# A change to a kernel

A Trainium2 kernel in raw Bass. Each change is traced through the code before it is run; then its result is given, and at the end why.

## The inputs

From the reference program:

~~~python
kernel_name = 'mk_lm_tower_d1_tok_ids512_r4_483175'
~~~

The reference program's inputs, by name, type and shape:

~~~text
x: int32 [2, 1024]
L0_tok_emb_table: float32 [125, 128]
L0_tok_conv_w: float32 [128, 4, 2]
L0_attn_Wq: float32 [512, 128]
L0_attn_Wk: float32 [512, 128]
L0_attn_Wv: float32 [512, 128]
L0_attn_Wo: float32 [128, 512]
L0_ffn_ln_g: float32 [128]
L0_ffn_ln_b: float32 [128]
L0_ffn_attn_w: float32 [128, 128]
L0_ffn_attn_b: float32 [128]
L0_ffn_gate_w: float32 [8, 128]
L0_ffn_fc1_w: float32 [8, 512, 128]
L0_ffn_fc1_b: float32 [8, 512]
L0_ffn_fc2_w: float32 [8, 128, 512]
L0_ffn_fc2_b: float32 [8, 128]
L0_ffn_next_w: float32 [128, 128]
L0_ffn_next_b: float32 [128]
~~~

## The kernel

This version passes the check below. Parts that the changes do not touch are left out, as marked.

~~~python
from contextlib import ExitStack
import concourse.bass as bass
from concourse import mybir
F32 = mybir.dt.float32
F32R = mybir.dt.float32r
I32 = mybir.dt.int32
ALU = mybir.AluOpType
ACT = mybir.ActivationFunctionType
AX = mybir.AxisListType
C = 128
B, S = 2, 1024
HEADS, D = 8, 64
PAIRS = HEADS // 2
STEPS = B * PAIRS
CHUNK = 128
NCH = B * S // CHUNK
KCH = S // CHUNK
GROUP = 4
NG = NCH // GROUP
E, HID = 8, 512
HC = HID // 128
DUOS = B * E // 2
TAPS = 2
EPS = 1e-5
SCALE = float(D) ** -0.5
BANK = 512
SLOTS = 3
UNITS = 2 * KCH
PARTS = KCH
TILES = KCH
CONV_BANK = (0, 1, 6, 7)
MAXES = [(v, qc, keys) for v in range(STEPS) for qc in range(KCH) for keys in range(2)]
AHEAD = 12
ROW_COUNT = 16 * 2 * GROUP
WARM_START = 24
VOCAB_ROWS = 128
EARLY_EXPERTS, LATE_EXPERTS = range(4), range(4, E)
LATE_FEATURES = ("features",)
PROLOGUE = ([("k", 0), ("q", 0)] + [("max", *m) for m in MAXES[:6]] + [LATE_FEATURES]
            + [("max", *m) for m in MAXES[6:AHEAD]])
VALUES_BEHIND = {("q", 0): (0, 1), ("max", *MAXES[2]): (2, 3, 4, 5), ("max", *MAXES[5]): (6, 7),
                 ("max", *MAXES[7]): (8, 9, 10, 11), ("max", *MAXES[10]): (12, 13, 14, 15)}
EXP_TABLE_BEHIND = ("max", *MAXES[6])
FFN_ITEMS = {(STEPS - 1, 0): [("wo",)], (STEPS - 1, 3): [("nt",)], (STEPS - 1, 5): [("xa",)], (STEPS - 1, 6): [("last den", 0)]}
PREFILLED = (2, 4, 6)
UNFILLED = ((0, 2, 0), (STEPS - 1, 4, 0), (STEPS - 1, 4, 1))
def units_of(s, part):
    return [(s, 2 * (part % 4) + i, part // 4) for i in range(2)]
def beside_values(s, part):
    items = []
    if part == 0 and s + 1 < STEPS:
        items += [("k", s + 1), ("q", s + 1)]
    if part == 3 and s > 0:
        items.append(("den", s - 1))
    return items + FFN_ITEMS.get((s, part), [])
def part_items(s, part):
    maxes = [("max", *m) for m in MAXES[AHEAD + 2 * (s * PARTS + part):][:2]]
    items = maxes[:1]
    items += [("exp", *u) for u in units_of(s, part)] + maxes[1:]
    beside = beside_values(s, part)
    items += beside
    if part % 4 < 3:
        items.append(("fill", *units_of(s, part + 1)[0]))
    if s > 0 or part > 0:
        items += [("pv", *u) for u in units_of(*divmod(s * PARTS + part - 1, PARTS))]
    if part == 0 and s > 0:
        items.append(("o", s - 1, 1))
    if part == 4:
        items += [("o", s, 0)] * (s + 1 < STEPS) + [("inv", s - 1)] * (s > 0)
    if s == STEPS - 1 and part in (1, 2, 3):
        items.append(("norms", part))
    return items
def step_items(s):
    items = [item for part in range(PARTS) for item in part_items(s, part)]
    if s == STEPS - 1:
        items += [("join",)] + [("pv", *u) for u in units_of(s, PARTS - 1)] + [("hidden",), ("last den", 1)]
    return items
NO_SLOT = ("join", "hidden", "pv", "o", "inv", "norms", "fill")
def numbered(items, first):
    n = first
    for item in items:
        if item[0] in NO_SLOT:
            yield item, None
        else:
            yield item, n
            n += 1
STEP_ITEMS = [step_items(s) for s in range(STEPS)]
FIRST = [len(PROLOGUE)]
for items_of_step in STEP_ITEMS:
    FIRST.append(FIRST[-1] + len([i for i in items_of_step if i[0] not in NO_SLOT]))
ALL_ITEMS = PROLOGUE + [i for items_of_step in STEP_ITEMS for i in items_of_step if i[0] not in NO_SLOT]
FIRST_SLOT, LATE_SLOT, SUMS_SLOT = ((FIRST[-1] - 3 + i) % SLOTS for i in range(3))
def unit(s, kc, half):
    return s * UNITS + half * KCH + kc
WHOLE_SLOT = ("exp", "max", "k", "q")
FILLED = [item[1:] for n, item in enumerate(ALL_ITEMS)
          if item[0] == "exp" and item[2] in PREFILLED and item[1:] not in UNFILLED and ALL_ITEMS[n - SLOTS][0] in WHOLE_SLOT]
def filled_up_to(turn):
    return len([u for u in FILLED if 2 * u[0] + u[2] <= turn])
def tile_added(s, kc):
    return s // 2 * (KCH - 1) + (kc - 1 if kc > 1 else kc + 1)
def sums_made(s, half):
    return s // 2 * (KCH - 1) + (KCH - 3 if (s, half) == (STEPS - 1, 1) else KCH - 1)
def build(nc, x, tables, w_in, wo_in, small_in, next_b, fc_in, out):
    VOCAB = VOCAB_ROWS
    with ExitStack() as ctx:
        def sem(name):
            return ctx.enter_context(nc.semaphore(name))
        def sb(name, shape, dt=F32, scope=ctx):
            return scope.enter_context(nc.sbuf_tensor(name, shape, dt))
        slots = [ctx.enter_context(nc.psum_tensor(f"slot{i}", [128, 2 * BANK], F32)) for i in range(SLOTS)]
        acc_o = ctx.enter_context(nc.psum_tensor("acc_o", [128, 2 * BANK], F32))
        def bank(k):
            t = slots[k // 2] if k < 2 * SLOTS else acc_o
            return t[:, (k % 2) * BANK:(k % 2 + 1) * BANK]
# ... lines 116 to 130 left out
        residual = sb("residual", [128, NCH, C])
        attn_out = sb("attn_out", [128, STEPS, S])
        v_all = sb("v_all", [128, STEPS, KCH, 2 * D])
# ... lines 134 to 138 left out
        with ExitStack() as att:
# ... lines 140 to 143 left out
            inv_flat = sb("inv_flat", [128, 2 * S // 128], F32, att)
            inv_sb = sb("inv_sb", [128, S], F32, att)
            def operands(p, scope):
                return [sb(f"{name}{p}", [128, S], F32R, scope) for name in ("q_round", "q_rest", "k_round", "k_rest", "max_rows_of")]
            probs = [sb(f"probs{i}", [128, 2, BANK], F32, att) for i in range(TILES)]
            half_maxes = sb("half_maxes", [128, 2, KCH, 2], F32, att)
            maxes = sb("maxes", [128, 2, KCH], F32R, att)
            max_planes = [sb(f"max_plane{i}", [128, 2 * BANK], F32, att) for i in range(2)]
            minus_rows = sb("minus_rows", [128, CHUNK], F32R, att)
            odd_operands = operands(1, att)
            with ExitStack() as early:
                xR = sb("xR", [C, B * S], F32R, early)
                xL = sb("xL", [C, B * S], F32R, early)
                q_round, q_rest, k_round, k_rest, max_rows_of = zip(operands(0, early), odd_operands)
                wR = sb("wR", [C, 2, PAIRS, 2 * D], F32R, early)
                wL = sb("wL", [C, 2, PAIRS, 2 * D], F32R, early)
            fc_late = sb("fc_late", [128, E - len(EARLY_EXPERTS), 2, HC, C], F32, att)
# ... lines 161 to 173 left out
        PAD = 2 * NCH * C
# ... lines 175 to 180 left out
        def expert(e):
            return fc_early[:, e] if e in EARLY_EXPERTS else fc_late[:, e - LATE_EXPERTS[0]]
# ... lines 183 to 195 left out
        v_filled, v_sb = sem("v_filled"), sem("v_sb")
# ... lines 197 to 201 left out
        exped = sem("exped")
        rounded = sem("rounded")
        split = sem("split")
        maxed = sem("maxed")
        max_joined = sem("max_joined")
        rows_loaded = sem("rows_loaded")
        rows_stored, plane_loaded, filled_in = sem("rows_stored"), sem("plane_loaded"), sem("filled_in")
        summed = [[sem(f"summed_{p}_{half}") for half in ("low", "high")] for p in ("even", "odd")]
        den_copied = sem("den_copied")
        o_copied = sem("o_copied")
# ... lines 212 to 217 left out
        h1_made = sem("h1_made")
# ... lines 219 to 224 left out
        wo_filled, nt_filled, xa_filled = sem("wo_filled"), sem("nt_filled"), sem("xa_filled")
# ... lines 226 to 228 left out
        def release(item):
            kind = item[0]
            if kind == "exp":
                return exped, unit(*item[1:]) + 1
            if kind in "qk":
                return split, 2 * item[1] + (1 if kind == "k" else 2)
            if kind == "max":
                return maxed, MAXES.index(item[1:]) + 1
            if kind == "features":
                return x_rest, NG
            if kind == "wo":
                return h1_made, 2
            if kind == "nt":
                return normT_made, 1
            if kind == "xa":
                return xa_made, 2
            return (inverted, STEPS + item[1]) if kind == "last den" else (den_copied, item[1] + 1)
        def head_rows(h):
            return slice(h * D, (h + 1) * D)
        last_pair = sums[STEPS % 2][0]
        duo_slots, late_slot = (slots[FIRST_SLOT], slots[SUMS_SLOT]), slots[LATE_SLOT]
        rows_dram = nc.dram_tensor("rows_scratch", [2, 2, BANK], F32, kind="Internal").ap()
        inv_dram = nc.dram_tensor("inv_scratch", [128, 2 * S // 128], F32, kind="Internal").ap()
        out_d = out.rearrange("b (j e p) c -> b j p e c", e=2, p=CHUNK)
        block = ctx.enter_context(nc.Block())
        @block.sync
        def _(sp):
# ... lines 256 to 274 left out
            def max_rows(v, half):
# ... lines 276 to 284 left out
                    for h in range(2):
                        sp.dma_start(max_rows_of[v % 2][h * D:h * D + 1, qc * CHUNK:(qc + 1) * CHUNK].bitcast(F32),
                                     maxes[:, h, qc:qc + 1].bitcast(F32)).then_inc(rows_loaded, 16)
                sp.wait_ge(rows_loaded, ROW_COUNT * (i + 1))
                if i > 1:
                    sp.wait_ge(plane_loaded, 16 * (i - 1))
                sp.dma_start(rows_dram[half], max_rows_of[v % 2][0:128:D, half * BANK:(half + 1) * BANK].bitcast(F32)).then_inc(rows_stored, 16)
                sp.wait_ge(rows_stored, 16 * i + 16)
                if i > 1:
                    sp.wait_ge(filled_in, filled_up_to(i - 2))
                sp.dma_start(max_planes[half][:, :], rows_dram[half:half + 1].rearrange("a h n -> a (h n)").partition_broadcast(128)
                             .rearrange("p a n -> p (a n)")).then_inc(plane_loaded, 16)
            def load_experts(which, loaded):
                for e in which:
                    sp.dma_start(expert(e), fc_in[e]).then_inc(loaded, 16)
# ... lines 300 to 302 left out
            for s in range(STEPS):
# ... lines 304 to 310 left out
                if s in (PAIRS, PAIRS + 1):
                    load_experts(early[s % PAIRS * 2:][:2], fc_loaded[0])
                elif s == STEPS - 2:
                    sp.wait_ge(split, 2 * STEPS)
                    load_experts(late[:2], fc_loaded[1])
            load_experts(late[2:], fc_loaded[1])
            for d in range(DUOS):
# ... lines 318 to 325 left out
        def _(pe):
# ... lines 327 to 345 left out
            def x_to_features(g, to):
                for j in range(GROUP):
                    last = pe.transpose(to[:, j * CHUNK:(j + 1) * CHUNK], x1[:, g * GROUP + j, :], ident[:, :])
                return last
# ... lines 350 to 364 left out
            def prep_item(item, slot):
                kind = item[0]
                if kind != "features":
                    v = item[1]
                    p = v % 2
                if kind in "qk":
                    w = "qk".index(kind)
                    for half in range(2):
                        if v == 0 and kind == "k":
                            pe.wait_ge(x_rest, half + 1)
                        cols = slice(v // PAIRS * S + half * BANK, v // PAIRS * S + (half + 1) * BANK)
                        for i, (ws, xs) in enumerate(((wR, xR), (wL, xR), (wR, xL))):
                            last = pe.matmul(slot[:, half * BANK:(half + 1) * BANK], ws[:, w, v % PAIRS, :], xs[:, cols],
                                             start=(i == 0), stop=(i == 2))
                elif kind == "features":
                    pe.wait_ge(x_late_normed, 1)
                    for g in range(NG // B, NG):
                        last = x_to_features(g, slot[:, g % (NG // B) * BANK:(g % (NG // B) + 1) * BANK])
                else:
                    _, _, qc, half = item
                    if qc == 0 and half == 0:
                        pe.wait_ge(rounded, 2 * v + 2)
                    for h in range(2):
                        last = pe.matmul(slot[:, h * BANK:(h + 1) * BANK],
                                         q_round[p][head_rows(h), qc * CHUNK:(qc + 1) * CHUNK],
                                         k_round[p][head_rows(h), half * BANK:(half + 1) * BANK], start=True, stop=True)
                last.then_inc(filled, 1)
            def wo_half(b, half, slot):
                for j in range(half * GROUP, (half + 1) * GROUP):
                    for r in range(PAIRS):
                        last = pe.matmul(slot[:, j * C:(j + 1) * C], attn_out[:, b * PAIRS + r, j * CHUNK:(j + 1) * CHUNK],
                                         woT[:, r, :], start=(r == 0), stop=(r == PAIRS - 1))
                return last
            def norm_transposed(b, slot):
                pe.wait_ge(n2_made, KCH * (b + 1))
                for j in range(KCH):
                    last = pe.transpose(slot[:, j * CHUNK:(j + 1) * CHUNK], normed2[:, j, :], ident[:, :])
                return last
# ... lines 403 to 412 left out
            def ffn_item(item, slot):
                kind = item[0]
                if kind == "wo":
                    pe.wait_ge(normalised, PAIRS)
                    pe.wait_ge(wo_loaded, 16)
                    wo_half(0, 0, slot)
                    last = wo_half(0, 1, slot)
                elif kind == "nt":
                    last = norm_transposed(0, slot)
                else:
# ... lines 423 to 425 left out
                last.then_inc(filled, 1)
            def scores(item, slot):
                _, s, kc, half = item
                p, keys, cols = s % 2, slice(kc * CHUNK, (kc + 1) * CHUNK), slice(half * BANK, (half + 1) * BANK)
                if kc == 0 and half == 0:
                    pe.wait_ge(split, 2 * s + 2)
                terms = [(k_round[p], q_round[p]), (k_round[p], q_rest[p]), (k_rest[p], q_round[p])]
                ahead = item[1:] in FILLED
                if not ahead:
                    terms.append((minus_rows, max_rows_of[p]))
                for i, (ks, qs) in enumerate(terms):
                    if i == 3 and kc == 0:
                        pe.wait_ge(rows_loaded, ROW_COUNT * (2 * s + half + 1))
                    for h in range(2):
                        stationary = ks[head_rows(h), :] if i == 3 else ks[head_rows(h), keys]
                        last = pe.matmul(slot[:, h * BANK:(h + 1) * BANK], stationary, qs[head_rows(h), cols],
                                         start=(i == 0 and not ahead), stop=(i == len(terms) - 1), skip_group_check=ahead)
                last.then_inc(filled, 1)
            def weigh_values(item):
                _, s, kc, half = item
                cols = slice(half * BANK, (half + 1) * BANK)
                pe.wait_ge(exped, unit(s, kc, half) + 1)
                if kc == 0 and s > 0:
                    pe.wait_ge(o_copied, 2 * s - 1 + half)
                for h in range(2):
                    last = pe.matmul(acc_o[head_rows(h), cols], v_all[:, s, kc, head_rows(h)],
                                     probs[unit(s, kc, half) % TILES][:, h, :], start=(kc == 0), stop=(kc == KCH - 1))
                last.then_inc(pv_done, 1)
            def denominators(s, slot):
                for half in range(2):
                    pe.wait_ge(summed[s % 2][half], sums_made(s, half))
                for half in range(2):
                    for h in range(2):
                        quad = 32 * (2 * h + half)
                        last = pe.matmul(slot[quad:quad + 32, 0:BANK], ones[:, 0:32], sums[s % 2][half][:, h, :], start=True, stop=True)
                last.then_inc(filled, 1)
# ... lines 462 to 473 left out
            def hidden(d):
                if d == 0:
                    for loaded, experts in zip(fc_loaded, (EARLY_EXPERTS, LATE_EXPERTS)):
                        pe.wait_ge(loaded, 16 * len(experts))
                    pe.wait_ge(*release(ALL_ITEMS[-3]))
                    pe.wait_ge(xa_made, 2)
                elif d == 1:
                    pe.wait_ge(inverted, STEPS + 1)
# ... lines 482 to 519 left out
            for s in range(STEPS):
                for item, n in numbered(STEP_ITEMS[s], FIRST[s]):
# ... lines 522 to 524 left out
                        hidden(0)
                    if n is None:
                        continue
                    slot = slots[n % SLOTS]
                    if item[0] == "exp" and item[1:] in FILLED:
                        pe.wait_ge(filled_in, FILLED.index(item[1:]) + 1)
                    else:
                        pe.wait_ge(*release(ALL_ITEMS[n - SLOTS]))
                    if item[0] == "exp":
                        scores(item, slot)
                    elif item[0] == "den":
# ... lines 536 to 541 left out
                        prep_item(item, slot)
            def late_wo(half):
                pe.wait_ge(last_normalised, half + 1)
                wo_half(1, half, late_slot).then_inc(wo_filled, 1)
            pe.wait_ge(*release(ALL_ITEMS[-2]))
            pe.wait_ge(normalised, STEPS - 1)
            late_wo(0)
            second(0)
# ... lines 550 to 568 left out
        def _(act):
# ... lines 570 to 578 left out
            def x_round(g, source):
                act.copy(xR[:, g * BANK:(g + 1) * BANK], source).then_inc(x_rounded, 1)
# ... lines 581 to 595 left out
                act.wait_ge(xt_filled, g + 1)
                x_round(g, bank(CONV_BANK[g]))
            def act_item(item, n):
                kind, slot = item[0], slots[n % SLOTS]
                if kind == "exp":
                    _, s, kc, half = item
                    u = unit(s, kc, half)
                    act.wait_ge(filled, n + 1)
                    if u >= TILES:
                        act.wait_ge(pv_done, u - TILES + 1)
                        before = (u - TILES) // UNITS
                        act.wait_ge(summed[before % 2][1 - half], tile_added(before, kc))
                    act.activation(probs[u % TILES][:, :, :].rearrange("p h n -> p (h n)"), slot[:, :],
                                   ACT.Exp, scale=SCALE).then_inc(exped, 1)
                elif kind == "features":
                    act.wait_ge(filled, n + 1)
                    for g in range(NG // B, NG):
                        x_round(g, slot[:, g % (NG // B) * BANK:(g % (NG // B) + 1) * BANK])
                elif kind in "qk":
                    act.wait_ge(filled, n + 1)
                    act.copy((q_round if kind == "q" else k_round)[item[1] % 2][:, :], slot[:, :]).then_inc(rounded, 1)
                elif kind == "den":
                    act.wait_ge(filled, n + 1)
                    if item[1] > 0:
                        act.wait_ge(den_spread, 16 * item[1])
                    act.copy(den_sb[:, :], slot[:, 0:BANK]).then_inc(den_copied, 1)
                elif kind == "nt":
                    act.wait_ge(filled, n + 1)
                    norm_t(0, slot)
                elif kind == "xa":
                    act.wait_ge(filled, n + 1)
                    for half in range(2):
                        xa_copy(0, half, slot)
            def ln_sqrt(b):
                act.wait_ge(ln_aggr, KCH * (b + 1))
                act.activation(std[:, 0, :], mv[:, :, 1], ACT.Sqrt, bias=eps[:, 0:1]).then_inc(ln_std, 1)
                act.activation(std[:, 1, :], mv[:, :, 1], ACT.Sqrt, scale=1.0 + EPS,
                               bias=eps_squared[:, 0:1]).then_inc(ln_std, 1)
# ... lines 634 to 644 left out
            def value_copy(t):
                b, kc = divmod(t, KCH)
                act.wait_ge(v_filled, t + 1)
                act.copy(v_all[:, b * PAIRS:(b + 1) * PAIRS, kc, :],
                         bank(6 + t % 2).rearrange("p (r d) -> p r d", r=PAIRS)).then_inc(v_sb, 1)
            def fill(unit_item):
                _, s, kc, half = unit_item
                n = ALL_ITEMS.index(("exp", s, kc, half))
                act.wait_ge(*release(ALL_ITEMS[n - SLOTS]))
                act.wait_ge(plane_loaded, 16 * (2 * s + half) + 16)
                act.activation(slots[n % SLOTS][:, :], max_planes[half][:, :], ACT.Copy, scale=-1.0).then_inc(filled_in, 1)
            def o_copy(s, half):
                cols = slice(half * BANK, (half + 1) * BANK)
                if s == 0 and half == 0:
                    act.wait_ge(residual_made, NG)
                act.wait_ge(pv_done, unit(s, KCH - 1, half) + 1)
                act.copy(attn_out[:, s, cols], acc_o[:, cols]).then_inc(o_copied, 1)
            for n, item in enumerate(PROLOGUE):
                act_item(item, n)
                if n == 1:
# ... lines 665 to 669 left out
                    value_copy(t)
            for s in range(STEPS):
                for item, n in numbered(STEP_ITEMS[s], FIRST[s]):
                    if item[0] == "fill" and item[1:] in FILLED:
                        fill(item)
                    elif item[0] == "o":
                        o_copy(item[1], item[2])
                    elif item == ("norms", 1):
                        ln_sqrt(0)
# ... lines 679 to 700 left out
            def late_norm_t():
                act.wait_ge(nt_filled, 1)
                norm_t(1, late_slot)
# ... lines 704 to 723 left out
        def _(dve):
# ... lines 725 to 753 left out
            def x_rests(g, source):
                dve.wait_ge(x_rounded, g + 1)
                dve.tensor_tensor(xL[:, g * BANK:(g + 1) * BANK], source,
                                  xR[:, g * BANK:(g + 1) * BANK].bitcast(F32), ALU.subtract).then_inc(x_rest, 1)
            def weight_rests(w):
                dve.wait_ge(weights_sb, 2 - w)
                dve.tensor_tensor(wL[:, w, :, :], raw_w[:, w],
                                  wR[:, w, :, :].bitcast(F32), ALU.subtract).then_inc(w_rest, 1)
            def dve_item(item, n):
                kind, slot = item[0], slots[n % SLOTS]
                if kind == "features":
                    for g in range(NG // B, NG):
                        x_rests(g, slot[:, g % (NG // B) * BANK:(g % (NG // B) + 1) * BANK])
                elif kind in "qk":
                    v = item[1]
                    whole, rest = (q_round, q_rest) if kind == "q" else (k_round, k_rest)
                    dve.wait_ge(rounded, 2 * v + (1 if kind == "k" else 2))
                    dve.tensor_tensor(rest[v % 2][:, :], slot[:, :], whole[v % 2][:, :].bitcast(F32),
                                      ALU.subtract).then_inc(split, 1)
                elif kind == "max":
                    _, v, qc, keys = item
                    dve.wait_ge(filled, n + 1)
# ... lines 776 to 784 left out
                        dve.reduce_max(maxes[:, :, own], half_maxes[:, :, own, :], AX.X).then_inc(max_joined, 1)
                elif kind == "wo":
                    dve.wait_ge(filled, n + 1)
                    for half in range(2):
                        add_and_stats(0, half, slot)
                elif kind == "last den":
                    half = item[1]
                    cols = slice(half * BANK, (half + 1) * BANK)
                    dve.wait_ge(filled, n + 1)
                    dve.reciprocal(attn_out[:, STEPS - 1, cols], slot[:, 0:BANK]).then_inc(inverted, 1)
                    dve.wait_ge(inverted, STEPS + half)
                    dve.wait_ge(pv_done, unit(STEPS - 1, KCH - 1, half) + 1)
                    dve.tensor_tensor(attn_out[:, STEPS - 1, cols], acc_o[:, cols], attn_out[:, STEPS - 1, cols],
                                      ALU.mult).then_inc(last_normalised, 1)
            def join_last_pair():
                dve.wait_ge(den_copied, STEPS - 1)
                dve.wait_ge(exped, unit(STEPS - 1, KCH - 1, 1) + 1)
                dve.tensor_tensor(last_pair[:, :, :], probs[KCH - 2][:, :, :], probs[KCH - 1][:, :, :], ALU.add).then_inc(joined, 1)
            def invert(s):
                dve.wait_ge(den_spread, s * 16 + 16)
                dve.reciprocal(inv_flat[:, :], den_flat[:, :]).then_inc(inverted, 1)
            def add_and_stats(b, half, slot):
                own = range(half * GROUP, (half + 1) * GROUP)
                chunks = slice(b * KCH + half * GROUP, b * KCH + (half + 1) * GROUP)
                if b == 0 and half == 0:
                    dve.wait_ge(residual_made, NG)
                if b == 1 and half == 0:
                    dve.wait_ge(n1_made, KCH)
                dve.tensor_tensor(residual[:, chunks, :], slot[:, half * BANK:(half + 1) * BANK]
                                  .rearrange("p (t c) -> p t c", c=C), residual[:, chunks, :], ALU.add).then_inc(h1_made, 1)
                dve.wait_ge(h1_made, 2 * b + half + 1)
                for j in own:
                    dve.bn_stats(stats[:, j, :], residual[:, b * KCH + j, :]).then_inc(ln_stats, 1)
                for j in own:
                    dve.wait_ge(ln_stats, b * KCH + j + 1)
                    dve.bn_aggr(mv[:, j, :], stats[:, j, :]).then_inc(ln_aggr, 1)
# ... lines 821 to 871 left out
            def z_bias(d):
                dve.wait_ge(z_filled, d + 1)
                if d >= 2:
                    dve.wait_ge(z_made, d - 1)
                dve.tensor_tensor(z_pre[d % 2],
                                  acc_o[:, (d % 2) * BANK + 2 * CHUNK:(d % 2 + 1) * BANK].rearrange("p (e c) -> p e c", e=2),
                                  next_b_row[:, :].unsqueeze(1).broadcast_to([128, 2, C]), ALU.add).then_inc(z_biased, 1)
            def late_add_and_stats(half):
                dve.wait_ge(wo_filled, half + 1)
                add_and_stats(1, half, late_slot)
            late_add_and_stats(0)
            y_bias(0)
            z_bias(0)
# ... lines 885 to 969 left out
_OUT = ((2, 1024, 128), "float32")
# ... lines 971 to 992 left out
def kernel(**inputs):
# ... lines 994 to 998 left out
    for name, a in laid_out(inputs).items():
        arrays[f"in_{name}"] = a
        args.append(nc.dram_tensor(f"in_{name}", a.shape, mybir.dt.from_np(a.dtype), kind="ExternalInput").ap())
    args.append(nc.dram_tensor("out_h", _OUT[0], mybir.dt.from_np(np.dtype(_OUT[1])), kind="ExternalOutput").ap())
# ... lines 1003 to 1006 left out
~~~

## The check

Each version is built for the chip and then run in the instruction-level simulator with its race detector on. The run must end, and the outputs must be finite and agree with the reference within bounds. A version can fail by a data race, a semaphore race, a deadlock, NaN or inf, wrong values, a read of memory that it has not written, or a refusal by the build. The simulator fills memory that was never written with NaN and refuses most reads of bytes that still belong to an earlier tile.

## Change 1, to the kernel above

~~~diff
--- before.py
+++ after.py
@@ -30,7 +30,7 @@
 TILES = KCH
 CONV_BANK = (0, 1, 6, 7)
 MAXES = [(v, qc, keys) for v in range(STEPS) for qc in range(KCH) for keys in range(2)]
-AHEAD = 12
+AHEAD = 10
 ROW_COUNT = 16 * 2 * GROUP
 WARM_START = 24
 VOCAB_ROWS = 128
@@ -39,28 +39,26 @@
 PROLOGUE = ([("k", 0), ("q", 0)] + [("max", *m) for m in MAXES[:6]] + [LATE_FEATURES]
             + [("max", *m) for m in MAXES[6:AHEAD]])
 VALUES_BEHIND = {("q", 0): (0, 1), ("max", *MAXES[2]): (2, 3, 4, 5), ("max", *MAXES[5]): (6, 7),
-                 ("max", *MAXES[7]): (8, 9, 10, 11), ("max", *MAXES[10]): (12, 13, 14, 15)}
+                 ("max", *MAXES[7]): (8, 9, 10, 11), ("max", *MAXES[9]): (12, 13, 14, 15)}
 EXP_TABLE_BEHIND = ("max", *MAXES[6])
-FFN_ITEMS = {(STEPS - 1, 0): [("wo",)], (STEPS - 1, 3): [("nt",)], (STEPS - 1, 5): [("xa",)], (STEPS - 1, 6): [("last den", 0)]}
-PREFILLED = (2, 4, 6)
-UNFILLED = ((0, 2, 0), (STEPS - 1, 4, 0), (STEPS - 1, 4, 1))
+FFN_ITEMS = {(STEPS - 1, 0): [("wo", 1)], (STEPS - 1, 3): [("nt",)], (STEPS - 1, 5): [("xa",)], (STEPS - 1, 6): [("last den", 0)]}
+def chunk_of(kc):
+    return kc // 2 + kc % 2 * (KCH // 2)
 def units_of(s, part):
     return [(s, 2 * (part % 4) + i, part // 4) for i in range(2)]
-def beside_values(s, part):
-    items = []
-    if part == 0 and s + 1 < STEPS:
-        items += [("k", s + 1), ("q", s + 1)]
+def side_item(s, part):
+    if s == STEPS - 1 and part == 0:
+        return [("wo", 0)]
+    if s + 1 < STEPS and part in (0, 1, 2, 4):
+        return [{0: ("k", s + 1, 0), 1: ("k", s + 1, 1), 2: ("q", s + 1, 0), 4: ("q", s + 1, 1)}[part]]
+    return []
+def part_items(s, part):
+    maxes = [("max", *m) for m in MAXES[AHEAD + 2 * (s * PARTS + part):][:2]]
+    items = maxes[:1] + side_item(s, part)
+    items += [("exp", *u) for u in units_of(s, part)] + maxes[1:]
     if part == 3 and s > 0:
         items.append(("den", s - 1))
-    return items + FFN_ITEMS.get((s, part), [])
-def part_items(s, part):
-    maxes = [("max", *m) for m in MAXES[AHEAD + 2 * (s * PARTS + part):][:2]]
-    items = maxes[:1]
-    items += [("exp", *u) for u in units_of(s, part)] + maxes[1:]
-    beside = beside_values(s, part)
-    items += beside
-    if part % 4 < 3:
-        items.append(("fill", *units_of(s, part + 1)[0]))
+    items += FFN_ITEMS.get((s, part), [])
     if s > 0 or part > 0:
         items += [("pv", *u) for u in units_of(*divmod(s * PARTS + part - 1, PARTS))]
     if part == 0 and s > 0:
@@ -75,7 +73,7 @@
     if s == STEPS - 1:
         items += [("join",)] + [("pv", *u) for u in units_of(s, PARTS - 1)] + [("hidden",), ("last den", 1)]
     return items
-NO_SLOT = ("join", "hidden", "pv", "o", "inv", "norms", "fill")
+NO_SLOT = ("join", "hidden", "pv", "o", "inv", "norms")
 def numbered(items, first):
     n = first
     for item in items:
@@ -89,14 +87,18 @@
 for items_of_step in STEP_ITEMS:
     FIRST.append(FIRST[-1] + len([i for i in items_of_step if i[0] not in NO_SLOT]))
 ALL_ITEMS = PROLOGUE + [i for items_of_step in STEP_ITEMS for i in items_of_step if i[0] not in NO_SLOT]
-FIRST_SLOT, LATE_SLOT, SUMS_SLOT = ((FIRST[-1] - 3 + i) % SLOTS for i in range(3))
+FIRST_SLOT, LATE_SLOT, SUMS_SLOT = range(SLOTS)
+SIDE = SLOTS
+def place(item):
+    if item[0] == "exp":
+        return item[2] % 2
+    return SUMS_SLOT if item[0] in ("max", "nt", "xa", "last den") else SIDE
+PLACES = [n % SLOTS for n in range(len(PROLOGUE))] + [place(item) for item in ALL_ITEMS[len(PROLOGUE):]]
+def item_before(n):
+    held = [m for m in range(n) if PLACES[m] == PLACES[n]]
+    return ALL_ITEMS[held[-1]] if held else None
 def unit(s, kc, half):
     return s * UNITS + half * KCH + kc
-WHOLE_SLOT = ("exp", "max", "k", "q")
-FILLED = [item[1:] for n, item in enumerate(ALL_ITEMS)
-          if item[0] == "exp" and item[2] in PREFILLED and item[1:] not in UNFILLED and ALL_ITEMS[n - SLOTS][0] in WHOLE_SLOT]
-def filled_up_to(turn):
-    return len([u for u in FILLED if 2 * u[0] + u[2] <= turn])
 def tile_added(s, kc):
     return s // 2 * (KCH - 1) + (kc - 1 if kc > 1 else kc + 1)
 def sums_made(s, half):
@@ -144,17 +146,18 @@
             inv_flat = sb("inv_flat", [128, 2 * S // 128], F32, att)
             inv_sb = sb("inv_sb", [128, S], F32, att)
             def operands(p, scope):
-                return [sb(f"{name}{p}", [128, S], F32R, scope) for name in ("q_round", "q_rest", "k_round", "k_rest", "max_rows_of")]
+                steps = [sb(f"{name}{p}", [128, 2 * (KCH // 2 - 1) * CHUNK], F32R, scope) for name in ("k_step_round", "k_step_rest")]
+                return steps + [sb(f"k_rest{p}", [128, 2 * CHUNK], F32R, scope)] + [sb(f"{name}{p}", [128, S], F32R, scope) for name in ("q_round", "q_rest", "k_round", "max_rows_of")]
             probs = [sb(f"probs{i}", [128, 2, BANK], F32, att) for i in range(TILES)]
             half_maxes = sb("half_maxes", [128, 2, KCH, 2], F32, att)
             maxes = sb("maxes", [128, 2, KCH], F32R, att)
-            max_planes = [sb(f"max_plane{i}", [128, 2 * BANK], F32, att) for i in range(2)]
+            k_before = sb("k_before", [128, (KCH // 2 - 1) * CHUNK], F32, att)
             minus_rows = sb("minus_rows", [128, CHUNK], F32R, att)
             odd_operands = operands(1, att)
             with ExitStack() as early:
                 xR = sb("xR", [C, B * S], F32R, early)
                 xL = sb("xL", [C, B * S], F32R, early)
-                q_round, q_rest, k_round, k_rest, max_rows_of = zip(operands(0, early), odd_operands)
+                k_step_round, k_step_rest, k_rest, q_round, q_rest, k_round, max_rows_of = zip(operands(0, early), odd_operands)
                 wR = sb("wR", [C, 2, PAIRS, 2 * D], F32R, early)
                 wL = sb("wL", [C, 2, PAIRS, 2 * D], F32R, early)
             fc_late = sb("fc_late", [128, E - len(EARLY_EXPERTS), 2, HC, C], F32, att)
@@ -205,7 +208,7 @@
         maxed = sem("maxed")
         max_joined = sem("max_joined")
         rows_loaded = sem("rows_loaded")
-        rows_stored, plane_loaded, filled_in = sem("rows_stored"), sem("plane_loaded"), sem("filled_in")
+        k_copied, step_rounded, step_partly, step_split = (sem(n) for n in ("k_copied", "step_rounded", "step_partly", "step_split"))
         summed = [[sem(f"summed_{p}_{half}") for half in ("low", "high")] for p in ("even", "odd")]
         den_copied = sem("den_copied")
         o_copied = sem("o_copied")
@@ -231,23 +234,30 @@
             if kind == "exp":
                 return exped, unit(*item[1:]) + 1
             if kind in "qk":
-                return split, 2 * item[1] + (1 if kind == "k" else 2)
+                return split, pieces_before(item) + (len(item[2:]) or 2)
             if kind == "max":
                 return maxed, MAXES.index(item[1:]) + 1
             if kind == "features":
                 return x_rest, NG
             if kind == "wo":
-                return h1_made, 2
+                return h1_made, item[1] + 1
             if kind == "nt":
                 return normT_made, 1
             if kind == "xa":
                 return xa_made, 2
             return (inverted, STEPS + item[1]) if kind == "last den" else (den_copied, item[1] + 1)
+        def pieces_before(item):
+            return 4 * item[1] + 2 * (item[0] == "q") + sum(item[2:])
+        def pieces_of(item, slot):
+            return [(piece, slot[:, i * BANK:(i + 1) * BANK]) for i, piece in enumerate(item[2:] or (0, 1))]
+        def place_of(n):
+            return slots[PLACES[n]] if PLACES[n] < SLOTS else acc_o[:, BANK:2 * BANK]
+        def out_bank(s, half):
+            return acc_o[:, BANK:2 * BANK] if (s, half) == (STEPS - 1, 1) else acc_o[:, 0:BANK]
         def head_rows(h):
             return slice(h * D, (h + 1) * D)
         last_pair = sums[STEPS % 2][0]
         duo_slots, late_slot = (slots[FIRST_SLOT], slots[SUMS_SLOT]), slots[LATE_SLOT]
-        rows_dram = nc.dram_tensor("rows_scratch", [2, 2, BANK], F32, kind="Internal").ap()
         inv_dram = nc.dram_tensor("inv_scratch", [128, 2 * S // 128], F32, kind="Internal").ap()
         out_d = out.rearrange("b (j e p) c -> b j p e c", e=2, p=CHUNK)
         block = ctx.enter_context(nc.Block())
@@ -285,15 +295,6 @@
                     for h in range(2):
                         sp.dma_start(max_rows_of[v % 2][h * D:h * D + 1, qc * CHUNK:(qc + 1) * CHUNK].bitcast(F32),
                                      maxes[:, h, qc:qc + 1].bitcast(F32)).then_inc(rows_loaded, 16)
-                sp.wait_ge(rows_loaded, ROW_COUNT * (i + 1))
-                if i > 1:
-                    sp.wait_ge(plane_loaded, 16 * (i - 1))
-                sp.dma_start(rows_dram[half], max_rows_of[v % 2][0:128:D, half * BANK:(half + 1) * BANK].bitcast(F32)).then_inc(rows_stored, 16)
-                sp.wait_ge(rows_stored, 16 * i + 16)
-                if i > 1:
-                    sp.wait_ge(filled_in, filled_up_to(i - 2))
-                sp.dma_start(max_planes[half][:, :], rows_dram[half:half + 1].rearrange("a h n -> a (h n)").partition_broadcast(128)
-                             .rearrange("p a n -> p (a n)")).then_inc(plane_loaded, 16)
             def load_experts(which, loaded):
                 for e in which:
                     sp.dma_start(expert(e), fc_in[e]).then_inc(loaded, 16)
@@ -311,7 +312,7 @@
                 if s in (PAIRS, PAIRS + 1):
                     load_experts(early[s % PAIRS * 2:][:2], fc_loaded[0])
                 elif s == STEPS - 2:
-                    sp.wait_ge(split, 2 * STEPS)
+                    sp.wait_ge(split, 4 * STEPS)
                     load_experts(late[:2], fc_loaded[1])
             load_experts(late[2:], fc_loaded[1])
             for d in range(DUOS):
@@ -369,30 +370,30 @@
                     p = v % 2
                 if kind in "qk":
                     w = "qk".index(kind)
-                    for half in range(2):
+                    for half, piece in pieces_of(item, slot):
                         if v == 0 and kind == "k":
                             pe.wait_ge(x_rest, half + 1)
                         cols = slice(v // PAIRS * S + half * BANK, v // PAIRS * S + (half + 1) * BANK)
                         for i, (ws, xs) in enumerate(((wR, xR), (wL, xR), (wR, xL))):
-                            last = pe.matmul(slot[:, half * BANK:(half + 1) * BANK], ws[:, w, v % PAIRS, :], xs[:, cols],
-                                             start=(i == 0), stop=(i == 2))
+                            last = pe.matmul(piece, ws[:, w, v % PAIRS, :], xs[:, cols], start=(i == 0), stop=(i == 2))
                 elif kind == "features":
                     pe.wait_ge(x_late_normed, 1)
                     for g in range(NG // B, NG):
                         last = x_to_features(g, slot[:, g % (NG // B) * BANK:(g % (NG // B) + 1) * BANK])
                 else:
                     _, _, qc, half = item
-                    if qc == 0 and half == 0:
-                        pe.wait_ge(rounded, 2 * v + 2)
+                    if qc % GROUP == 0 and half == 0:
+                        pe.wait_ge(rounded, 4 * v + 3 + qc // GROUP)
                     for h in range(2):
                         last = pe.matmul(slot[:, h * BANK:(h + 1) * BANK],
                                          q_round[p][head_rows(h), qc * CHUNK:(qc + 1) * CHUNK],
                                          k_round[p][head_rows(h), half * BANK:(half + 1) * BANK], start=True, stop=True)
                 last.then_inc(filled, 1)
-            def wo_half(b, half, slot):
+            def wo_half(b, half, to):
                 for j in range(half * GROUP, (half + 1) * GROUP):
+                    own = slice((j - half * GROUP) * C, (j - half * GROUP + 1) * C)
                     for r in range(PAIRS):
-                        last = pe.matmul(slot[:, j * C:(j + 1) * C], attn_out[:, b * PAIRS + r, j * CHUNK:(j + 1) * CHUNK],
+                        last = pe.matmul(to[:, own], attn_out[:, b * PAIRS + r, j * CHUNK:(j + 1) * CHUNK],
                                          woT[:, r, :], start=(r == 0), stop=(r == PAIRS - 1))
                 return last
             def norm_transposed(b, slot):
@@ -415,8 +416,7 @@
                 if kind == "wo":
                     pe.wait_ge(normalised, PAIRS)
                     pe.wait_ge(wo_loaded, 16)
-                    wo_half(0, 0, slot)
-                    last = wo_half(0, 1, slot)
+                    last = wo_half(0, item[1], slot)
                 elif kind == "nt":
                     last = norm_transposed(0, slot)
                 else:
@@ -426,29 +426,33 @@
                 last.then_inc(filled, 1)
             def scores(item, slot):
                 _, s, kc, half = item
-                p, keys, cols = s % 2, slice(kc * CHUNK, (kc + 1) * CHUNK), slice(half * BANK, (half + 1) * BANK)
+                p, cols = s % 2, slice(half * BANK, (half + 1) * BANK)
                 if kc == 0 and half == 0:
-                    pe.wait_ge(split, 2 * s + 2)
-                terms = [(k_round[p], q_round[p]), (k_round[p], q_rest[p]), (k_rest[p], q_round[p])]
-                ahead = item[1:] in FILLED
-                if not ahead:
-                    terms.append((minus_rows, max_rows_of[p]))
-                for i, (ks, qs) in enumerate(terms):
+                    pe.wait_ge(split, 4 * s + 4)
+                if kc < 2:
+                    whole, rest = slice(chunk_of(kc) * CHUNK, (chunk_of(kc) + 1) * CHUNK), slice(kc * CHUNK, (kc + 1) * CHUNK)
+                    terms = [(k_round[p], whole, q_round[p]), (k_round[p], whole, q_rest[p]), (k_rest[p], rest, q_round[p]),
+                             (minus_rows, slice(0, CHUNK), max_rows_of[p])]
+                else:
+                    at = (chunk_of(kc) - kc % 2 - 1) * CHUNK
+                    own = slice(at, at + CHUNK)
+                    terms = [(k_step_round[p], own, q_round[p]), (k_step_round[p], own, q_rest[p]), (k_step_rest[p], own, q_round[p])]
+                for i, (ks, keys, qs) in enumerate(terms):
                     if i == 3 and kc == 0:
                         pe.wait_ge(rows_loaded, ROW_COUNT * (2 * s + half + 1))
                     for h in range(2):
-                        stationary = ks[head_rows(h), :] if i == 3 else ks[head_rows(h), keys]
-                        last = pe.matmul(slot[:, h * BANK:(h + 1) * BANK], stationary, qs[head_rows(h), cols],
-                                         start=(i == 0 and not ahead), stop=(i == len(terms) - 1), skip_group_check=ahead)
+                        last = pe.matmul(slot[:, h * BANK:(h + 1) * BANK], ks[head_rows(h), keys], qs[head_rows(h), cols],
+                                         start=(i == 0 and kc < 2), stop=(i == len(terms) - 1), skip_group_check=(kc > 1))
                 last.then_inc(filled, 1)
             def weigh_values(item):
                 _, s, kc, half = item
-                cols = slice(half * BANK, (half + 1) * BANK)
                 pe.wait_ge(exped, unit(s, kc, half) + 1)
-                if kc == 0 and s > 0:
-                    pe.wait_ge(o_copied, 2 * s - 1 + half)
+                if (s, kc, half) == (STEPS - 1, 0, 1):
+                    pe.wait_ge(den_copied, STEPS - 1)
+                elif kc == 0 and s + half > 0:
+                    pe.wait_ge(o_copied, 2 * s + half)
                 for h in range(2):
-                    last = pe.matmul(acc_o[head_rows(h), cols], v_all[:, s, kc, head_rows(h)],
+                    last = pe.matmul(out_bank(s, half)[head_rows(h), :], v_all[:, s, chunk_of(kc), head_rows(h)],
                                      probs[unit(s, kc, half) % TILES][:, h, :], start=(kc == 0), stop=(kc == KCH - 1))
                 last.then_inc(pv_done, 1)
             def denominators(s, slot):
@@ -475,7 +479,7 @@
                 if d == 0:
                     for loaded, experts in zip(fc_loaded, (EARLY_EXPERTS, LATE_EXPERTS)):
                         pe.wait_ge(loaded, 16 * len(experts))
-                    pe.wait_ge(*release(ALL_ITEMS[-3]))
+                    pe.wait_ge(exped, unit(STEPS - 1, KCH - 2, 1) + 1)
                     pe.wait_ge(xa_made, 2)
                 elif d == 1:
                     pe.wait_ge(inverted, STEPS + 1)
@@ -525,11 +529,11 @@
                         hidden(0)
                     if n is None:
                         continue
-                    slot = slots[n % SLOTS]
-                    if item[0] == "exp" and item[1:] in FILLED:
-                        pe.wait_ge(filled_in, FILLED.index(item[1:]) + 1)
+                    slot, held = place_of(n), item_before(n)
+                    if held:
+                        pe.wait_ge(*release(held))
                     else:
-                        pe.wait_ge(*release(ALL_ITEMS[n - SLOTS]))
+                        pe.wait_ge(v_sb, NCH)
                     if item[0] == "exp":
                         scores(item, slot)
                     elif item[0] == "den":
@@ -542,8 +546,8 @@
                         prep_item(item, slot)
             def late_wo(half):
                 pe.wait_ge(last_normalised, half + 1)
-                wo_half(1, half, late_slot).then_inc(wo_filled, 1)
-            pe.wait_ge(*release(ALL_ITEMS[-2]))
+                wo_half(1, half, late_slot[:, half * BANK:(half + 1) * BANK]).then_inc(wo_filled, 1)
+            pe.wait_ge(exped, unit(STEPS - 1, KCH - 1, 1) + 1)
             pe.wait_ge(normalised, STEPS - 1)
             late_wo(0)
             second(0)
@@ -596,7 +600,7 @@
                 act.wait_ge(xt_filled, g + 1)
                 x_round(g, bank(CONV_BANK[g]))
             def act_item(item, n):
-                kind, slot = item[0], slots[n % SLOTS]
+                kind, slot = item[0], place_of(n)
                 if kind == "exp":
                     _, s, kc, half = item
                     u = unit(s, kc, half)
@@ -613,7 +617,13 @@
                         x_round(g, slot[:, g % (NG // B) * BANK:(g % (NG // B) + 1) * BANK])
                 elif kind in "qk":
                     act.wait_ge(filled, n + 1)
-                    act.copy((q_round if kind == "q" else k_round)[item[1] % 2][:, :], slot[:, :]).then_inc(rounded, 1)
+                    whole = (q_round if kind == "q" else k_round)[item[1] % 2]
+                    for half, piece in pieces_of(item, slot):
+                        if kind == "k":
+                            if 2 * item[1] + half > 0:
+                                act.wait_ge(step_split, 2 * item[1] + half)
+                            act.copy(k_before[:, :], piece[:, 0:BANK - CHUNK]).then_inc(k_copied, 1)
+                        act.copy(whole[:, half * BANK:(half + 1) * BANK], piece).then_inc(rounded, 1)
                 elif kind == "den":
                     act.wait_ge(filled, n + 1)
                     if item[1] > 0:
@@ -647,18 +657,12 @@
                 act.wait_ge(v_filled, t + 1)
                 act.copy(v_all[:, b * PAIRS:(b + 1) * PAIRS, kc, :],
                          bank(6 + t % 2).rearrange("p (r d) -> p r d", r=PAIRS)).then_inc(v_sb, 1)
-            def fill(unit_item):
-                _, s, kc, half = unit_item
-                n = ALL_ITEMS.index(("exp", s, kc, half))
-                act.wait_ge(*release(ALL_ITEMS[n - SLOTS]))
-                act.wait_ge(plane_loaded, 16 * (2 * s + half) + 16)
-                act.activation(slots[n % SLOTS][:, :], max_planes[half][:, :], ACT.Copy, scale=-1.0).then_inc(filled_in, 1)
             def o_copy(s, half):
                 cols = slice(half * BANK, (half + 1) * BANK)
                 if s == 0 and half == 0:
                     act.wait_ge(residual_made, NG)
                 act.wait_ge(pv_done, unit(s, KCH - 1, half) + 1)
-                act.copy(attn_out[:, s, cols], acc_o[:, cols]).then_inc(o_copied, 1)
+                act.copy(attn_out[:, s, cols], out_bank(s, half)).then_inc(o_copied, 1)
             for n, item in enumerate(PROLOGUE):
                 act_item(item, n)
                 if n == 1:
@@ -670,9 +674,7 @@
                     value_copy(t)
             for s in range(STEPS):
                 for item, n in numbered(STEP_ITEMS[s], FIRST[s]):
-                    if item[0] == "fill" and item[1:] in FILLED:
-                        fill(item)
-                    elif item[0] == "o":
+                    if item[0] == "o":
                         o_copy(item[1], item[2])
                     elif item == ("norms", 1):
                         ln_sqrt(0)
@@ -760,16 +762,19 @@
                 dve.tensor_tensor(wL[:, w, :, :], raw_w[:, w],
                                   wR[:, w, :, :].bitcast(F32), ALU.subtract).then_inc(w_rest, 1)
             def dve_item(item, n):
-                kind, slot = item[0], slots[n % SLOTS]
+                kind, slot = item[0], place_of(n)
                 if kind == "features":
                     for g in range(NG // B, NG):
                         x_rests(g, slot[:, g % (NG // B) * BANK:(g % (NG // B) + 1) * BANK])
-                elif kind in "qk":
-                    v = item[1]
-                    whole, rest = (q_round, q_rest) if kind == "q" else (k_round, k_rest)
-                    dve.wait_ge(rounded, 2 * v + (1 if kind == "k" else 2))
-                    dve.tensor_tensor(rest[v % 2][:, :], slot[:, :], whole[v % 2][:, :].bitcast(F32),
-                                      ALU.subtract).then_inc(split, 1)
+                elif kind == "q":
+                    p = item[1] % 2
+                    for half, piece in pieces_of(item, slot):
+                        cols = slice(half * BANK, (half + 1) * BANK)
+                        dve.wait_ge(rounded, 4 * item[1] + 3 + half)
+                        dve.tensor_tensor(q_rest[p][:, cols], piece, q_round[p][:, cols].bitcast(F32), ALU.subtract).then_inc(split, 1)
+                elif kind == "k":
+                    for half, piece in pieces_of(item, slot):
+                        key_steps(item[1], half, piece)
                 elif kind == "max":
                     _, v, qc, keys = item
                     dve.wait_ge(filled, n + 1)
@@ -785,8 +790,7 @@
                         dve.reduce_max(maxes[:, :, own], half_maxes[:, :, own, :], AX.X).then_inc(max_joined, 1)
                 elif kind == "wo":
                     dve.wait_ge(filled, n + 1)
-                    for half in range(2):
-                        add_and_stats(0, half, slot)
+                    add_and_stats(0, item[1], slot)
                 elif kind == "last den":
                     half = item[1]
                     cols = slice(half * BANK, (half + 1) * BANK)
@@ -794,8 +798,22 @@
                     dve.reciprocal(attn_out[:, STEPS - 1, cols], slot[:, 0:BANK]).then_inc(inverted, 1)
                     dve.wait_ge(inverted, STEPS + half)
                     dve.wait_ge(pv_done, unit(STEPS - 1, KCH - 1, half) + 1)
-                    dve.tensor_tensor(attn_out[:, STEPS - 1, cols], acc_o[:, cols], attn_out[:, STEPS - 1, cols],
+                    dve.tensor_tensor(attn_out[:, STEPS - 1, cols], out_bank(STEPS - 1, half), attn_out[:, STEPS - 1, cols],
                                       ALU.mult).then_inc(last_normalised, 1)
+            def key_steps(v, half, piece):
+                p, count = v % 2, 2 * v + half + 1
+                width = BANK - CHUNK
+                own, first = slice(half * width, (half + 1) * width), slice(half * CHUNK, (half + 1) * CHUNK)
+                later, before = piece[:, CHUNK:BANK], k_before[:, :]
+                dve.wait_ge(k_copied, count)
+                dve.tensor_tensor(k_step_round[p][:, own], later, before, ALU.subtract).then_inc(step_rounded, 1)
+                dve.wait_ge(rounded, 4 * v + half + 1)
+                dve.wait_ge(step_rounded, count)
+                dve.tensor_tensor(later, later, k_step_round[p][:, own].bitcast(F32), ALU.subtract).then_inc(step_partly, 1)
+                dve.wait_ge(step_partly, count)
+                dve.tensor_tensor(k_step_rest[p][:, own], later, before, ALU.subtract).then_inc(step_split, 1)
+                dve.tensor_tensor(k_rest[p][:, first], piece[:, 0:CHUNK], k_round[p][:, half * BANK:half * BANK + CHUNK].bitcast(F32),
+                                  ALU.subtract).then_inc(split, 1)
             def join_last_pair():
                 dve.wait_ge(den_copied, STEPS - 1)
                 dve.wait_ge(exped, unit(STEPS - 1, KCH - 1, 1) + 1)
@@ -803,14 +821,14 @@
             def invert(s):
                 dve.wait_ge(den_spread, s * 16 + 16)
                 dve.reciprocal(inv_flat[:, :], den_flat[:, :]).then_inc(inverted, 1)
-            def add_and_stats(b, half, slot):
+            def add_and_stats(b, half, source):
                 own = range(half * GROUP, (half + 1) * GROUP)
                 chunks = slice(b * KCH + half * GROUP, b * KCH + (half + 1) * GROUP)
                 if b == 0 and half == 0:
                     dve.wait_ge(residual_made, NG)
                 if b == 1 and half == 0:
                     dve.wait_ge(n1_made, KCH)
-                dve.tensor_tensor(residual[:, chunks, :], slot[:, half * BANK:(half + 1) * BANK]
+                dve.tensor_tensor(residual[:, chunks, :], source
                                   .rearrange("p (t c) -> p t c", c=C), residual[:, chunks, :], ALU.add).then_inc(h1_made, 1)
                 dve.wait_ge(h1_made, 2 * b + half + 1)
                 for j in own:
@@ -878,7 +896,7 @@
                                   next_b_row[:, :].unsqueeze(1).broadcast_to([128, 2, C]), ALU.add).then_inc(z_biased, 1)
             def late_add_and_stats(half):
                 dve.wait_ge(wo_filled, half + 1)
-                add_and_stats(1, half, late_slot)
+                add_and_stats(1, half, late_slot[:, half * BANK:(half + 1) * BANK])
             late_add_and_stats(0)
             y_bias(0)
             z_bias(0)
~~~

### Trace

1. Hunks in order.
- Constants: `AHEAD` 12→10; the last values batch sits behind `MAXES[9]`; `PREFILLED`, `FILLED` and `fill` go; `chunk_of` and `side_item` arrive; k and q of later steps split into halves; `wo` splits in two.
- Places: exp uses slot `kc % 2`; max, nt, xa and last den use slot 2; the rest use `acc_o` bank 1.
- SBUF: `k_step_round`, `k_step_rest`, a short `k_rest` and `k_before` come; `max_planes` goes.
- Semaphores: `k_copied`, `step_rounded`, `step_partly`, `step_split` come; three go.
- sync: the plane block leaves `max_rows`; the `split` wait becomes `4 * STEPS`.
- PE: half pieces, accumulating scores, `out_bank`, new waits.
- ACT: `k_before` copy, `o_copy` source. DVE: `key_steps`, half `wo`.

2. Prologue places. Its length is 2+6+1+4 = 13, n = 0..12, in slots n % 3. The last users are n=12 in slot 0, n=10 in slot 1, n=11 in slot 2. `exp(0,0,0)` waits for the release of n=12 and the first later max for that of n=11. `acc_o` bank 1 has no earlier item, so `("k",1,0)` takes `pe.wait_ge(v_sb, NCH)` = 16. Values 12..15 come behind n=12, so that count is reachable, and both value banks have been read.

3. Does the running score add the right keys? kc = 0,2,4,6 gives chunks 0,1,2,3 in slot 0; kc = 1,3,5,7 gives chunks 4..7 in slot 1. `own = half*384` stores differences k[c+1]-k[c]. For kc=2, `at`=(1-0-1)*128=0; kc=3 gives (5-1-1)*128=384; kc=7 gives (7-1-1)*128=640, ending at 768, the buffer width. `v_all` uses the same `chunk_of`. The minus-max term enters once, at kc<2, and stays in the sum.

4. Do the PSUM bits survive? kc<2 starts each bank with `start=True`; each head has its own bank. Later kc use `start=False` with `skip_group_check`. The Trainium skill's PSUM page says engine accesses do not change the bits and allows a synchronised read mid-group. No other item is placed in slots 0 or 1 after the prologue until the tail. Each next matmul waits on `exped` of kc-2, the item before it in that slot.

5. `key_steps`, v=0, half 0. ACT copies 384 columns to `k_before` (`k_copied`=1), then the bank to `k_round` (`rounded`=1). DVE writes the rounded step after `k_copied` 1. It overwrites `later` only after `rounded` 1 and `step_rounded` 1, so ACT has finished with the bank. It waits `step_partly` 1 before the third op. The result is later-round-before, the residue. `k_rest` reads columns 0:128, which stay intact. Half 1 makes ACT wait `step_split` 1 before rewriting `k_before`. For v=7, half 1 the counts are 15 for that wait, 16 for the step counters and 30 for `rounded`; all match. Each DVE op has one PSUM input and one SBUF input, and the PSUM output is fp32.

6. Do ACT's second read and DVE's first read meet in one bank? After `k_copied`, ACT runs `act.copy(whole..., piece)` while DVE runs `later - before`. Nothing orders those two reads. The PSUM page warns that reads against reads by two engines in one bank and quadrant collide on silicon. Neither access writes the bank, so no stored byte depends on their order, and the first write has the `rounded` wait. This remains the largest doubt.

7. `split` counts 4 per v: k0, k1, q0, q1. `release` gives 2 and 4 for the whole prologue items and 4v+1..4v+4 for halves. Scores wait 4s+4; q1 is at part 4 of the step before. The `k_step` writes precede it in DVE's strict FIFO queue. Max index 16(s+1) falls at part 3 and waits `rounded` 4v+3, after q0 at part 2. qc=4 falls at part 7 and waits 4v+4, after q1.

8. Can row groups mix in `rows_loaded` now that the plane block's sync wait on it is gone? PE waits 128 at (0,0,0), before the matmul of max index 15, the last that group 1 needs (part 2). Group 2v+1 is awaited at part 4; the last max of group 2v+2 is index 16v+23, part 6. So a join over a whole group keeps them apart. The head of `max_rows` and the join condition are left out; the verdict does not lean on them. Rows for half 1 need index 16s+15, issued at part 2, ahead of part 4.

9. Output bank 0. pv(s,0,1) waits `o_copied` 2s+1, filled by `("o",s,0)` at part 4, before part 5. pv(s+1,0,0) waits 2s+2, filled at part 0, before part 1. For s=7, pv(7,0,0) waits 14; half 1 uses bank 1 and waits `den_copied` 7. den(6) itself waited `h1_made` 2, so both `wo` halves have been read. `last den` reads through the same `out_bank`.

10. Bank 1 cycle in a middle step: k0, k1, q0, den, q1, each released by its predecessor. `split` 32 on sync at s=6 needs q(7,1), issued at part 4 before `exp(6,0,1)` waits for rows. That piece needs den(5), which needs spread 4, already behind; the printed lines show no cycle.

11. Tail. `hidden(0)` waits exp(7,6,1), slot 0's last user; duo 1 in slot 2 waits `inverted` 9 = 7 inverts + 2. `late_wo` waits exp(7,7,1), slot 1's last user, and late halves go to distinct banks. `late_norm_t` keeps `late_slot`. The bodies of `second`, `third` and `ffn_item` are partly left out, with nothing guessed.

12. Space per partition. Operands go from 20480 to 3072*2+1024+16384 = 23552 bytes, twice: +6144. `k_before` adds 1536 and the planes free 8192: net -512. `fc_late` needs 16384, covered by `xR` and `xL`, whose readers ended by `split` 32.

13. Weighing. Values, counts, places and space all agree. The riskiest new access is DVE's in-place write of `later`, closed by `dve.wait_ge(rounded, 4 * v + half + 1)`. The open doubts are the unordered pair of reads in step 6 and the unseen join in step 8. The forecast is a pass with moderate confidence, a bank conflict being the likeliest failure.

Verdict before the run: it passes the check (chance of passing: 62 in 100).

### Result

The version failed with a data race.

~~~text
PsumBankConflict: PSUM bank conflict (core 0): DVE READ(slot0) and the earlier Activation READ(slot0) both use PSUM bank 0, partitions 0-31, and nothing orders them: the earlier instruction is Activation instruction #18 and engine DVE is only synchronized with Activation instructions through #17.
Prior Instruction I-2751 : ACT TensorCopy out=[dt.float32r@k_round0_set:[[1024, 128], [1, 512]]] in=[dt.float32@slot0_set:[[1024, 128], [1, 512]]]  update:S[rounded]++1
Current Instruction I-3652 : DVE TensorTensor wait:S[k_copied]>=1 out=[dt.float32r@k_step_round0_set:[[768, 128], [1, 384]]] in=[dt.float32@slot0_set+128:[[1024, 128], [1, 384]], dt.float32@k_before_set:[[384, 128], [1, 384]]] op=AluOpType.subtract  update:S[step_rounded]++1
~~~

## Trying a fix

Step 6 found this: `k_copied` 1 covers only ACT's #17, while #18, the `k_round0` copy, and DVE's first subtract both read slot0's bank 0. The `rounded` wait must stand before that subtract; in `key_steps` this mends both halves and every v.

~~~diff
--- before.py
+++ after.py
@@ -807,6 +807,6 @@
                 later, before = piece[:, CHUNK:BANK], k_before[:, :]
                 dve.wait_ge(k_copied, count)
+                dve.wait_ge(rounded, 4 * v + half + 1)
                 dve.tensor_tensor(k_step_round[p][:, own], later, before, ALU.subtract).then_inc(step_rounded, 1)
-                dve.wait_ge(rounded, 4 * v + half + 1)
                 dve.wait_ge(step_rounded, count)
                 dve.tensor_tensor(later, later, k_step_round[p][:, own].bitcast(F32), ALU.subtract).then_inc(step_partly, 1)
~~~

ACT raises `rounded` to `4 * v + half + 1` with its last read of that piece, so every DVE access to the bank then follows it. ACT's copy needs nothing from this subtract, and its next `k_before` write keeps the `step_split` wait, so no cycle or count changes, and no space is added. The remaining risk is a second fault, in a left-out tail line or the join in `max_rows`, that the early stop hid. Chance of passing: 77 in 100.

The patched version passed the check.

The pass confirms that the moved wait removes the reported conflict and that no second fault appears in the simulator; the patched version was not run on a chip. The patch cures the fault. It gives up only the overlap of DVE's first subtract with ACT's `k_round` copy of the same bank. The q branch already waits on `rounded` before it reads, so the printed lines show no other place to mend.

## Why change 1 failed

The rule that decides the case is the one in the Trainium skill's PSUM page: two engines may not access one bank and 32-partition quadrant at once, reads against reads included. Before the change, ACT read a k item once, and DVE waited for `rounded` before its only read.

A chip would be exposed too: the page reports an error status and mostly wrong data for colliding reads of ACT and DVE. An actual overlap was not run.

The trace in hindsight. Step 6 found the exact pair, said "Nothing orders those two reads" and cited the page that calls this a collision. It kept the pair as its largest doubt, but discounted it with "no stored byte depends on their order", which is a test for ordinary data hazards, not for banks. The page says colliding reads return wrong data, so the stored bytes can depend on it.

Step 5 recorded that DVE's first subtract waits only for `k_copied`, but asked whether ACT had finished with the bank only for the later in-place write. Step 13 named a bank conflict as the likeliest failure, yet called that in-place write the riskiest access and forecast a pass. The patched version uses that same wait, one line earlier.

Step 8 placed its indices correctly: with `AHEAD = 10`, part 2 of step s issues 16s+14 and 16s+15, and part 6 of step v issues 16v+22 and 16v+23.

To carry over. When a change splits one PSUM read into two with separate semaphores, check that another engine's access to that bank and quadrant is ordered against each of them, for example by a wait for the last; two reads by different engines there conflict when nothing orders them, even though neither writes.
